# A change to a kernel

A Trainium2 kernel in raw Bass. Each change is traced through the code before it is run; then its result is given, and at the end why.

## The inputs

From the reference program:

~~~python
kernel_name = 'mk_prb_d1_jaxref_r8_e1c778'
~~~

The reference program's inputs, by name, type and shape:

~~~text
L0_attn_x: float32 [1, 1024, 256]
L0_attn_Wq: float32 [256, 256]
L0_attn_Wk: float32 [256, 256]
L0_attn_Wv: float32 [256, 256]
L0_attn_Wg: float32 [256, 16]
L0_attn_bg: float32 [16]
L0_attn_Wo: float32 [256, 256]
L0_attn_bo: float32 [256]
L0_ffn_W_q: float32 [256, 128]
L0_ffn_keys: float32 [2, 64, 64]
L0_ffn_down_embed: float32 [512, 256]
L0_ffn_up_embed: float32 [512, 256]
L0_ffn_gate_w: float32 [256, 1024]
L0_ffn_up_w: float32 [256, 1024]
L0_ffn_down_w: float32 [1024, 256]
~~~

## The kernel

This version passes the check below. Parts that the changes do not touch are left out, as marked.

~~~python
from contextlib import ExitStack
import concourse.bass as bass
from concourse import mybir
F32 = mybir.dt.float32
F32R = mybir.dt.float32r
BF16 = mybir.dt.bfloat16
U32 = mybir.dt.uint32
ALU = mybir.AluOpType
ACT = mybir.ActivationFunctionType
AX = mybir.AxisListType
P = 128
N_TOK = 1024
HID = 256
KC = HID // P
NT = N_TOK // P
NG = NT
HEADS = 16
D = HID // HEADS
E1 = D + 1
HG = 2
HPG = HEADS // HG
INTER = 1024
MC = INTER // P
NEXP = 512
EC = NEXP // P
NKEY = 64
TOPK = 8
NXI = NEXP // NKEY
EPS_DEN = 1e-6
EPS_LN = 1e-5
BETA_MIN, BETA_MAX = 0.8, 0.9995
MARK = -3.0e38
HALVES = 2
HT = N_TOK // HALVES
GPH = NG // HALVES
CPH = NT // HALVES
RANKED = 2
PIECES = 2 * MC + EC
HI, LO = 0, 1
PASSES = ((HI, HI), (HI, LO), (LO, HI))
CONST_PARTS = [("rankweight", TOPK), ("xno", NXI * TOPK), ("chunkcol", NT), ("ident", P), ("cos", NT * D), ("sin", NT * D),
               ("headrows", HG * P), ("causal", P), ("headblock", HPG * E1), ("keyno", NKEY * TOPK)]
def const_columns():
    at, out = 0, {}
    for name, n in CONST_PARTS:
        out[name] = (at, at + n)
        at += n
    return out, at
def build(nc, x, Wq, Wk, Wv, Wg, bg, Wo, bo, W_qr, keys, down_embed, up_embed, gate_w, up_w, down_w, consts, out):
# ... lines 50 to 53 left out
    def rows(w):
        return w.rearrange("(k p) n -> p k n", p=P)
    with ExitStack() as ctx:
        def sb(name, shape, dt=F32):
            return ctx.enter_context(nc.sbuf_tensor(name, shape, dt))
        def sem(name):
            return ctx.enter_context(nc.semaphore(name))
        bank = [ctx.enter_context(nc.psum_tensor(f"bank{i}", [P, 512], F32)) for i in range(8)]
# ... lines 62 to 70 left out
        early_p = act_p[:, :, :, :].rearrange("p s m n -> p s (m n)")
# ... lines 72 to 82 left out
        ROPES = 3
# ... lines 84 to 89 left out
        N_EARLY = KC * 2 * HID + KC * (HID + HEADS) + KC * P + 2 * 2 * NKEY
        early = sb("early", [P, N_EARLY])
        sc = early[:, 0:2048].rearrange("p (u s i n) -> p u s i n", u=2, s=2, i=4)
        WVG, WQR, KEYS, WQK = range(4)
        EARLY = ((KC, HID + HEADS), (KC, P), (2, 2 * NKEY), (KC, 2 * HID))
        def early_at(i):
            return sum(k * n for k, n in EARLY[:i])
        def early_w(i, part=None):
            k, n = EARLY[i]
            t = early if part is None else early_p[:, part]
            return t[:, early_at(i):early_at(i + 1)].rearrange("p (k n) -> p k n", k=k)
# ... lines 101 to 140 left out
        def con(name):
            a, b = cols[name]
            if b <= n_kept:
                return cst[:, a:b]
            if name == "ident":
                return yrank[:, 6:8, :].rearrange("p g n -> p (g n)")
            return recur[:, a - cols["cos"][0]:b - cols["cos"][0]] if b <= n_rope else brief[:, a - n_rope:b - n_rope]
        rdec = sb("rdec", [P, NT, HEADS])
        endcol = sb("endcol", [P, NT])
        enddec = sb("enddec", [P, HG, NT])
# ... lines 151 to 153 left out
        START = (4, 2)
        def steps(H, q):
            return [(H * CPH + cl, q - START[H] - 4 * cl) for cl in range(CPH)]
# ... lines 157 to 170 left out
        S = {n: sem(n) for n in names}
        block = ctx.enter_context(nc.Block())
        def group_cols(g, within=N_TOK):
            T, j = divmod(g % (2 * within // (2 * P)), 2)
            return slice(T * 2 * P + j, (T + 1) * 2 * P - 1 + j, 2)
        PLACES = PIECES + GPH
        def gate_place(u):
            return (u // MC) * PLACES + 2 * (u % MC)
        def h_place(v):
            return (v // EC) * PLACES + 2 * MC + v % EC
        def fin_place(g):
            return (g // GPH) * PLACES + PIECES + g % GPH
        def place_bank(n):
            return bank[3 + n] if n < 2 else bank[(n - 2) % 3]
        def wait_place_free(eng, n):
            if n < 5:
                return
            H, q = divmod(n - 3, PLACES)
            if q < 2 * MC and q % 2 == 0:
                eng.wait_ge(S["silu_ready"], H * MC + q // 2 + 1)
            elif q < 2 * MC:
                eng.wait_ge(S["mlp_ready"], H * MC + q // 2 + 1)
            elif q < PIECES:
                eng.wait_ge(S["h_ready"], H * EC + q - 2 * MC + 1)
            else:
                eng.wait_ge(S["fin_ready"], H * GPH + q - PIECES + 1)
        def stage_items():
            for w, dst in ((gate_w, gate_p), (up_w, up_p)):
                for k in range(KC):
                    yield w[k * P:(k + 1) * P, :], INTER, dst[:, :, k, :]
            for i in range(2):
                yield rows(down_w)[:, 4 * i:4 * i + 4, :], 1024, down_p[:, :, 4 * i:4 * i + 4, :].rearrange("p s m n -> p s (m n)")
            yield rows(up_embed), 1024, ue_p[:, :, :, :].rearrange("p s m n -> p s (m n)")
            yield rows(Wo), 512, wo_p[:, :, :, :].rearrange("p s m n -> p s (m n)")
        staged = list(stage_items())
        def wait_split(eng, w):
            eng.wait_ge(S[f"stage{w % 2}_lo"], w // 2 + 1)
        def split_weights(eng, ops, w):
            _src, n, dst = staged[w]
            eng.wait_ge(S["stage_hi"], w + 1)
            ops.tensor_tensor(dst[:, LO], stage[:, w % 2, 0:n], dst[:, HI].bitcast(F32), ALU.subtract).then_inc(S[f"stage{w % 2}_lo"], 1)
# ... lines 212 to 246 left out
        def tok_parts(c, unit, which):
            src = phi[:, c, which * HID + unit * P:which * HID + (unit + 1) * P].rearrange("p (h d) -> p h d", d=D)
            dst = qk_tok[:, which, unit * HPG:(unit + 1) * HPG, :, :]
            twice = src.unsqueeze(2).broadcast_to([P, HPG, 2, D])
            if which == 0:
                return twice, dst[:, :, 0:4:2, :], dst[:, :, 1:4:2, :]
            return twice, dst[:, :, 0:2, :], dst[:, :, 2:4, :]
        @block.gpsimd
        def _(pool):
# ... lines 256 to 262 left out
            def rotate(t):
                pool.wait_ge(S["ropeAB_ready"], 2 * t + 2)
                a, b = (z.rearrange("p (h s d) -> p h s d", s=2, d=D // 2) for z in (ropeA[:, t % ROPES], phi[:, t]))
                for s in range(2):
                    g.tensor_tensor(a[:, :, s, :], a[:, :, s, :], b[:, :, 1 - s, :], ALU.add).then_inc(S["rot_ready"], 1)
            def key_scale(t):
                pool.wait_ge(S["phi_ready"], t + 1)
                pool.wait_ge(S["rdec_ready"], 1)
                kk = phi[:, t, HID:2 * HID].rearrange("p (h d) -> p h d", d=D)
                g.tensor_tensor(kk, kk, rdec[:, t].unsqueeze(2).broadcast_to([P, HEADS, D]), ALU.mult).then_inc(S["kp_ready"], 1)
            def tok_lo(c, unit):
                pool.wait_ge(S["tok_hi"], 4 * c + 2 * unit + 2)
                for which in range(2):
                    twice, hi, lo = tok_parts(c, unit, which)
                    g.tensor_tensor(lo, twice, hi.bitcast(F32), ALU.subtract).then_inc(S["tok_lo"], 1)
            def act_lo(u):
                pool.wait_ge(S["act_hi"], u + 1)
                g.tensor_tensor(act_p[:, LO, u % MC, :], sil[:, u % 2], act_p[:, HI, u % MC, :].bitcast(F32), ALU.subtract).then_inc(S["act_lo"], 1)
            def pair_sums():
                for side in range(2):
                    pool.wait_ge(S["top_ready"], NG * side + NG)
                g.tensor_tensor(pair.rearrange("p g (a b) -> p g a b", b=TOPK),
                                top[:, 0].unsqueeze(3).broadcast_to([P, NG, TOPK, TOPK]),
                                top[:, 1].unsqueeze(2).broadcast_to([P, NG, TOPK, TOPK]), ALU.add).then_inc(S["pair_ready"], 1)
            def weight_exponents():
                pool.wait_ge(S["topi_ready"], 2 * NG)
                g.tensor_tensor(xw[:], route[:, 0, :, 0:NXI], top[:, 0, :, 0:1].broadcast_to([P, NG, NXI]), ALU.subtract).then_inc(S["wdif_ready"], 1)
                g.tensor_tensor(yw, yw, top[:, 1, :, 0:1].broadcast_to([P, NG, NKEY]), ALU.subtract).then_inc(S["wdif_ready"], 1)
            def pair_exponents():
                pool.wait_ge(S["marked_ready"], NG)
                g.tensor_tensor(pair, pair, pair8[:, :, 0:1].broadcast_to([P, NG, TOPK * TOPK]), ALU.subtract).then_inc(S["pdif_ready"], 1)
            def weigh_pairs():
                pool.wait_ge(S["chosen_ready"], 1)
                pool.wait_ge(S["pexp_ready"], 1)
                g.tensor_tensor(pair, pair, chosen, ALU.mult).then_inc(S["psel_ready"], 1)
                pool.wait_ge(S["xmatch_ready"], 1)
                pool.wait_ge(S["rowcount_ready"], 1)
                g.tensor_tensor(xmatch, xmatch, rowcount[:].unsqueeze(2).broadcast_to([P, NG, NXI, TOPK]), ALU.mult).then_inc(S["xmatchc_ready"], 1)
            def scale_xw():
                pool.wait_ge(S["xw_exp"], 1)
                pool.wait_ge(S["rtotal_ready"], 1)
                g.tensor_tensor(xw[:], xw[:], rtotal[:].unsqueeze(2).broadcast_to([P, NG, NXI]), ALU.mult).then_inc(S["xw_ready"], 1)
            def probabilities(q):
                b = q % GPH
                pool.wait_ge(S["prob0_ready"], q + 1)
                pool.wait_ge(S["yw_exp"], 1)
                g.tensor_tensor(prob[:, b], prob[:, b], yw[:, q].unsqueeze(1).broadcast_to([P, NXI, NKEY]), ALU.mult).then_inc(S["prob1_ready"], 1)
                pool.wait_ge(S["prob1_ready"], q + 1)
                pool.wait_ge(S["xw_ready"], 1)
                g.tensor_tensor(prob[:, b], prob[:, b], xw[:, q].unsqueeze(2).broadcast_to([P, NXI, NKEY]), ALU.mult).then_inc(S["prob_ready"], 1)
            pool.wait_ge(S["early_hi"], 1)
            at_v = slice(early_at(WVG), early_at(WVG + 1))
            g.tensor_tensor(early_p[:, LO, at_v], early[:, at_v], early_p[:, HI, at_v].bitcast(F32), ALU.subtract).then_inc(S["v_w_lo"], 1)
            split_weights(pool, g, 0)
            split_weights(pool, g, 2)
            pair_sums()
            weight_exponents()
            for t in range(NT):
                rotate(t)
                if t == 3:
                    pair_exponents()
                if t == 6:
                    key_scale(0)
            tok_lo(0, 0)
            tok_lo(0, 1)
            act_lo(0)
            key_scale(1)
            act_lo(1)
            for H in range(HALVES):
                for q in range(START[0] if H == 0 else 0, PIECES):
                    if q < 2 * MC and q % 2 == 1:
                        act_lo(H * MC + q // 2)
                    for c, step in steps(H, q):
                        if step == 0 and c + 2 < NT:
# ... lines 337 to 348 left out
                    if (H, q) in ((0, 15), (0, 19), (1, 1), (1, 3)):
                        T = 2 * H + (q % 15 >= 3)
                        pool.wait_ge(S[f"x_again{T}"], 16)
                        pool.wait_ge(S["bo_in"], 16)
                        g.tensor_tensor(fin[:, 2 * T:2 * T + 2], fin[:, 2 * T:2 * T + 2], bo_sb.unsqueeze(1).broadcast_to([P, 2, HID]), ALU.add).then_inc(S["xb_ready"], 1)
        @block.scalar
        def _(act):
            a = nc.scalar
            a.dma_start(con("ident"), consts[:, cols["ident"][0]:cols["ident"][1]]).then_inc(S["ident_in"], 16)
            def root(T):
                act.wait_ge(S["std_in"], T + 1)
                a.activation(std[:, 2 * T:2 * T + 2], std[:, 2 * T:2 * T + 2], ACT.Sqrt).then_inc(S["std_ready"], 1)
            root(0)
            act.wait_ge(S["ident_in"], 16)
            a.activation(identr[:], con("ident"), ACT.Copy).then_inc(S["identr_ready"], 1)
            root(1)
            root(2)
            def early_hi(i, j, when, count, event):
                act.wait_ge(S[when], count)
                at = slice(early_at(i), early_at(j))
                a.activation(early_p[:, HI, at], early[:, at], ACT.Copy).then_inc(S[event], 1)
            def xnT_hi(g):
                act.wait_ge(S["xnT_done"], g + 1)
                a.activation(xnT[:, HI, :, group_cols(g)], bank[g % 3][:, 0:2 * P].rearrange("p (k n) -> p k n", k=KC), ACT.Copy).then_inc(S["xnT_hi"], 1)
            def qrT_hi(half):
                act.wait_ge(S["qr_done"], half + 1)
                a.activation(qrT[:, HI, half * 512:half * 512 + 512], bank[3 + half][:], ACT.Copy).then_inc(S["qrT_hi"], 1)
            def copy_route(half):
                act.wait_ge(S["route_done"], half + 1)
                a.activation(route[:, half].rearrange("p g n -> p (g n)"), bank[(5, 3)[half]][:], ACT.Copy).then_inc(S["route_ready"], 1)
            def copy_v(t):
                act.wait_ge(S["v_done"], t + 1)
                b = bank[6 + t % 2]
                a.activation(v1[:, t, :, 0:D], b[:, 0:HID].rearrange("p (h d) -> p h d", d=D), ACT.Copy).then_inc(S["v_ready"], 1)
                a.activation(beta[:, t * HEADS:(t + 1) * HEADS], b[:, HID:HID + HEADS], ACT.Copy).then_inc(S["z_ready"], 1)
            def weights_hi(w):
                _src, n, dst = staged[w]
                act.wait_ge(S[f"stage{w % 2}_in"], 16 * (w // 2 + 1))
                a.activation(dst[:, HI], stage[:, w % 2, 0:n], ACT.Copy).then_inc(S["stage_hi"], 1)
            def tok_hi(c, unit):
                act.wait_ge(S["kp_ready"], c + 1)
                if c >= 1:
                    act.wait_ge(S["t_done"], 4 * (c - 1) + 2 * unit + 2)
                for which in range(2):
                    twice, hi, _lo = tok_parts(c, unit, which)
                    a.activation(hi, twice, ACT.Copy).then_inc(S["tok_hi"], 1)
            def silu(u):
                act.wait_ge(S["gate_done"], u + 1)
                if u >= 2:
                    act.wait_ge(S["act_lo"], u - 1)
                a.activation(sil[:, u % 2], place_bank(gate_place(u))[:], ACT.Silu).then_inc(S["silu_ready"], 1)
            def act_hi(u):
                act.wait_ge(S["mlp_ready"], u + 1)
                a.activation(act_p[:, HI, u % MC, :], sil[:, u % 2], ACT.Copy).then_inc(S["act_hi"], 1)
            xnT_hi(0)
            xnT_hi(1)
# ... lines 405 to 417 left out
            weights_hi(1)
            act.wait_ge(S["v1_ones"], 1)
            copy_v(0)
            copy_v(1)
# ... lines 422 to 430 left out
            for k in range(KC):
                act.wait_ge(S["deT_done"], k + 1)
                a.activation(deT[:, HI, k], bank[(4, 5)[k]][:], ACT.Copy).then_inc(S["deT_hi"], 1)
            act.wait_ge(S["zb_ready"], 1)
            a.activation(beta, beta, ACT.Exp, scale=-1.0).then_inc(S["zexp_ready"], 1)
            weights_hi(3)
            for t in range(NT):
                act.wait_ge(S["rot_ready"], 2 * t + 2)
                a.activation(phi[:, t], ropeA[:, t % ROPES], ACT.Relu).then_inc(S["feat_in"], 1)
                a.activation(ropeA[:, t % ROPES], ropeA[:, t % ROPES], ACT.Exp).then_inc(S["feat_in"], 1)
                if t == 2:
                    act.wait_ge(S["wdif_ready"], 2)
                    a.activation(xw[:], xw[:], ACT.Exp).then_inc(S["xw_exp"], 1)
                    a.activation(yw, yw, ACT.Exp).then_inc(S["yw_exp"], 1)
                if t == 5:
                    act.wait_ge(S["pdif_ready"], 1)
                    a.activation(pair, pair, ACT.Exp).then_inc(S["pexp_ready"], 1)
            tok_hi(0, 0)
            tok_hi(0, 1)
            silu(0)
            silu(1)
            act_hi(0)
            act_hi(1)
            def copy_round(c, r):
                act.wait_ge(S["t_done"], 4 * c + r + 1)
                if c >= 1:
                    act.wait_ge(S["s_done"], 4 * (c - 1) + 2 * (r // 2) + 2)
                if c == CPH and r == 0:
                    act.wait_ge(S["fin_done"], GPH)
                a.activation(qk4[:, r], bank[5][:].rearrange("p (w i n) -> p w i n", w=2, i=2), ACT.Copy).then_inc(S["t_ready_act"], 1)
            def copy_qT(c):
                act.wait_ge(S["qT_done"], c)
                a.activation(qT, bank[7][:, 0:HID].rearrange("p (k n) -> p k n", k=HG), ACT.Copy).then_inc(S["qT_ready"], 1)
            def yT_hi(c):
                act.wait_ge(S["yT_done"], c + 1)
                at = (c % CPH) * P
                a.activation(yT[:, HI, :, at:at + P], bank[7][:, 0:HID].rearrange("p (k n) -> p k n", k=HG), ACT.Copy).then_inc(S["yT_hi"], 1)
            def coef_hi(g):
                act.wait_ge(S["coefprod_ready"], g + 1)
                if g % GPH >= 2:
                    act.wait_ge(S["fin_done"], g - 1)
                a.activation(coef[:, g % 2, HI], hT[:, :, group_cols(g, HT)], ACT.Copy).then_inc(S["coef_hi"], 1)
            def attention(H, q):
                for c, step in steps(H, q):
                    if step == 0:
                        copy_round(c, 0)
                    if step == 2:
                        copy_round(c, 2)
                    if step == 4 and c >= 1:
                        copy_qT(c)
                    if step == 6:
                        yT_hi(c)
                for c, step in steps(H, q):
                    if step in (1, 3) and c + 1 < NT:
                        tok_hi(c + 1, step // 2)
            for H in range(HALVES):
                for q in range(START[0] if H == 0 else 0, PIECES):
                    if q < 2 * MC and q % 2 == 0:
                        silu(H * MC + q // 2)
                    elif q >= 2 * MC:
                        v = H * EC + q - 2 * MC
                        act.wait_ge(S["h_done"], v + 1)
                        if v == 0:
                            act.wait_ge(S["yrank_steps"], 4 * (NG // RANKED))
                        a.activation(hT[:, v % EC, :], place_bank(h_place(v))[:], ACT.Silu).then_inc(S["h_ready"], 1)
                    attention(H, q)
                    if q < 2 * MC and q % 2 == 1:
                        act_hi(H * MC + q // 2)
                    if H == 0 and q in (4, 6, 8, 10):
                        weights_hi(2 + q // 2)
                attention(H, PIECES)
                for i in range(GPH):
                    coef_hi(H * GPH + i)
                    attention(H, PIECES + i + 1)
        @block.tensor
        def _(pe):
            t_ = nc.tensor
            def product(out_, pairs_):
                n = len(pairs_) * len(PASSES)
                i = 0
                for lhs, rhs in pairs_:
                    for a, b in PASSES:
                        mm = t_.matmul(out_, lhs(a), rhs(b), start=i == 0, stop=i == n - 1)
                        i += 1
                return mm
            def gate_or_up(u, w_p, n, event):
                m, half = u % MC, u // MC
                if u == 0:
                    pe.wait_ge(S["xnT_lo"], NG)
                    for w in ((0, 1) if w_p is gate_p else (2, 3)):
                        wait_split(pe, w)
                wait_place_free(pe, n)
                product(place_bank(n)[:], [(lambda s, k=k: w_p[:, s, k, m * P:(m + 1) * P], lambda s, k=k: xnT[:, s, k, half * HT:(half + 1) * HT])
                                           for k in range(KC)]).then_inc(S[event], 1)
            PRELUDE = {t: (u, w_p, gate_place(u) + i, ("gate_done", "up_done")[i])
                       for t, (u, i, w_p) in zip((3, 4, 5, 6), ((0, 0, gate_p), (0, 1, up_p), (1, 0, gate_p), (1, 1, up_p)))}
            pe.wait_ge(S["identr_ready"], 1)
            def transpose_xn(g):
                pe.wait_ge(S["xn_ready"], g + 1)
                if g >= 3:
                    pe.wait_ge(S["xnT_lo"], g - 2)
                for k in range(KC):
                    mm = t_.transpose(bank[g % 3][:, k * P:(k + 1) * P], xn[:, g % 2, k * P:(k + 1) * P], ident)
                mm.then_inc(S["xnT_done"], 1)
            def queries(half):
                pe.wait_ge(S["route_w_lo"], 1)
                pe.wait_ge(S["xnT_lo"], 4 * half + 4)
                product(bank[3 + half][:], [(lambda s, k=k: early_w(WQR, s)[:, k, :], lambda s, k=k: xnT[:, s, k, half * 512:half * 512 + 512])
                                            for k in range(KC)]).then_inc(S["qr_done"], 1)
            def routing(half):
                pe.wait_ge(S["qrT_lo"], half + 1)
                for i in range(4):
                    c = (4 * half + i) * P
                    mm = product(bank[(5, 3)[half]][:, i * P:(i + 1) * P], [(lambda s: qrT[:, s, c:c + P], lambda s: early_w(KEYS, s)[:, half, :])])
                mm.then_inc(S["route_done"], 1)
            def v_and_z(t):
                if t == 0:
                    pe.wait_ge(S["v_w_lo"], 1)
                if t % 2 == 0:
                    pe.wait_ge(S["xnT_lo"], t + 2)
                if t >= 2:
                    pe.wait_ge(S["z_ready"], t - 1)
                product(bank[6 + t % 2][:, 0:HID + HEADS], [(lambda s, k=k: xnT[:, s, k, t * P:(t + 1) * P], lambda s, k=k: early_w(WVG, s)[:, k, :])
                                                            for k in range(KC)]).then_inc(S["v_done"], 1)
# ... lines 555 to 576 left out
            for t in range(NT):
                if t >= 2:
                    pe.wait_ge(S["ropeAB_ready"], 2 * (t - 1))
                product(bank[6 + t % 2][:], [(lambda s, k=k: xnT[:, s, k, t * P:(t + 1) * P], lambda s, k=k: early_w(WQK, s)[:, k, :])
                                             for k in range(KC)]).then_inc(S["qk_done"], 1)
                if t == 1:
                    pe.wait_ge(S["beta_ready"], 1)
                    pe.wait_ge(S["deT_lo"], KC)
                    t_.transpose(bank[5][:, 0:P], beta, ident).then_inc(S["betaT_done"], 1)
                if t in PRELUDE:
                    gate_or_up(*PRELUDE[t])
                if t == 4:
                    pe.wait_ge(S["rdecT_ready"], 1)
                    t_.transpose(bank[5][:, 0:P], decT, ident).then_inc(S["rdec_done"], 1)
                    pe.wait_ge(S["consts_in"], 48)
                    for hg in range(HG):
                        mm = t_.matmul(bank[5][:, P + hg * NT:P + (hg + 1) * NT], con("headrows")[:, hg * P:(hg + 1) * P], endcol[:], start=True, stop=True)
                    mm.then_inc(S["enddec_done"], 1)
            def down_embed_products(v):
                e, half = v % EC, v // EC
                n = h_place(v)
                wait_place_free(pe, n)
                if v == 0:
                    pe.wait_ge(S["deT_lo"], KC)
                product(place_bank(n)[:], [(lambda s, k=k: deT[:, s, k, e * P:(e + 1) * P], lambda s, k=k: xnT[:, s, k, half * HT:(half + 1) * HT])
                                           for k in range(KC)]).then_inc(S["h_done"], 1)
            def transpose_round(c, r):
                pe.wait_ge(S["tok_lo"], 4 * c + 2 * (r // 2) + 2)
                if c == 0 and r == 0:
                    pe.wait_ge(S["rdec_ready"], 1)
                    pe.wait_ge(S["enddec_ready"], 1)
                if r % 2 == 1:
                    pe.wait_ge(S["t_ready_act"], 2 * c + r // 2 + 1)
# ... lines 610 to 633 left out
            def chunk_update(c):
                if c == 0:
                    pe.wait_ge(S["ropeAB_ready"], 2 * NT)
                else:
                    pe.wait_ge(S["y_ready"], c)
                for hg in range(HG):
                    mm = t_.matmul(bank[6][:, hg * HPG * E1:(hg + 1) * HPG * E1], phi[:, c, HID + hg * P:HID + (hg + 1) * P],
                                   v1[:, c, hg * HPG:(hg + 1) * HPG, :].rearrange("p h e -> p (h e)"), start=True, stop=True)
                mm.then_inc(S["u_done"], 1)
            def q_transposes(c):
                pe.wait_ge(S["yT_lo"], c)
                if c >= 2:
                    pe.wait_ge(S["y_done"], c)
                for k in range(HG):
                    mm = t_.transpose(bank[7][:, k * P:(k + 1) * P], phi[:, c, k * P:(k + 1) * P], ident)
                mm.then_inc(S["qT_done"], 1)
            def y_transposes(c):
                pe.wait_ge(S["y_ready"], c + 1)
                if c >= 1:
                    pe.wait_ge(S["qT_ready"], c)
                for k in range(HG):
                    mm = t_.transpose(bank[7][:, k * P:(k + 1) * P], y[:, k * HPG:(k + 1) * HPG, :].rearrange("p h d -> p (h d)"), ident)
                mm.then_inc(S["yT_done"], 1)
# ... lines 657 to 674 left out
            def prob_transposes(g):
                pe.wait_ge(S["prob_ready"], g + 1)
                pe.wait_ge(S["beyond2_ready"], g // GPH + 1)
                if g % GPH >= 2:
                    pe.wait_ge(S["coefprod_ready"], g - 1)
                elif g % GPH == 0:
                    pe.wait_ge(S["sc_ready"], 4 * CPH * (g // GPH + 1))
                for e in range(EC):
                    mm = t_.transpose(bank[3 + g % 2][:, e * P:(e + 1) * P], prob[:, g % GPH, 2 * e:2 * e + 2, :].rearrange("p i j -> p (i j)"), ident)
                mm.then_inc(S["pT_done"], 1)
            def attention(H, q):
                for c, step in steps(H, q):
                    if step == 4:
                        scores(c, 1)
                        if c >= 1:
                            q_transposes(c)
                    if step == 5:
                        outputs(c)
                    if step == 6:
                        y_transposes(c)
                for c, step in steps(H, q):
                    if step in (0, 1, 3):
                        transpose_round(c, step)
                    if step == 2:
                        scores(c, 0)
                        transpose_round(c, 2)
                        if c < NT - 1:
                            chunk_update(c)
# ... lines 703 to 741 left out
        def _(dve):
            v = nc.vector
            def statistics(T):
                dve.wait_ge(S[f"x{T}_in"], 16)
                for g in (2 * T, 2 * T + 1):
                    v.bn_stats(stats[:, g, :], x_sb[:, g, :]).then_inc(S["stat_ready"], 1)
                for g in (2 * T, 2 * T + 1):
                    dve.wait_ge(S["stat_ready"], g + 1)
                    v.bn_aggr(mv[:, g, :], stats[:, g, :]).then_inc(S["aggr_ready"], 1)
                dve.wait_ge(S["aggr_ready"], 2 * T + 2)
                v.tensor_scalar(std[:, 2 * T:2 * T + 2], mv[:, 2 * T:2 * T + 2, 1], EPS_LN, None, ALU.add).then_inc(S["std_in"], 1)
            def xnT_lo(g):
                dve.wait_ge(S["xnT_hi"], g + 1)
                gc = group_cols(g)
                v.tensor_tensor(xnT[:, LO, :, gc], bank[g % 3][:, 0:2 * P].rearrange("p (k n) -> p k n", k=KC), xnT[:, HI, :, gc].bitcast(F32),
                                ALU.subtract).then_inc(S["xnT_lo"], 1)
            def qrT_lo(half):
                dve.wait_ge(S["qrT_hi"], half + 1)
                v.tensor_tensor(qrT[:, LO, half * 512:half * 512 + 512], bank[3 + half][:], qrT[:, HI, half * 512:half * 512 + 512].bitcast(F32),
                                ALU.subtract).then_inc(S["qrT_lo"], 1)
            statistics(0)
            statistics(1)
            for T in range(NG // 2):
# ... lines 765 to 767 left out
                for g in (2 * T, 2 * T + 1):
                    if g >= 2:
                        dve.wait_ge(S["xnT_done"], g - 1)
                    v.tensor_scalar(xn[:, g % 2, :], x_sb[:, g, :], mv[:, g, 0:1], rstd[:, g:g + 1], ALU.subtract, ALU.mult).then_inc(S["xn_ready"], 1)
                    if g >= 2:
                        xnT_lo(g - 2)
                if T + 2 < NG // 2:
                    statistics(T + 2)
            xnT_lo(NG - 2)
            xnT_lo(NG - 1)
            dve.wait_ge(S["route_w_hi"], 1)
            at = slice(early_at(WQR), early_at(WQK))
            v.tensor_tensor(early_p[:, LO, at], early[:, at], early_p[:, HI, at].bitcast(F32), ALU.subtract).then_inc(S["route_w_lo"], 1)
            dve.wait_ge(S["early_hi"], 2)
            at = slice(early_at(WQK), N_EARLY)
            v.tensor_tensor(early_p[:, LO, at], early[:, at], early_p[:, HI, at].bitcast(F32), ALU.subtract).then_inc(S["qk_w_lo"], 1)
            qrT_lo(0)
            qrT_lo(1)
            dve.wait_ge(S["consts_in"], 48)
            for dst, src in ((keyno[:].rearrange("p j b -> p (j b)"), "keyno"), (rankweight[:], "rankweight"), (causal[:], "causal"), (headblock[:], "headblock")):
                v.tensor_copy(dst, con(src)).then_inc(S["bf_consts"], 1)
            split_weights(dve, v, 1)
# ... lines 790 to 800 left out
            for k in range(KC):
                dve.wait_ge(S["deT_hi"], k + 1)
                v.tensor_tensor(deT[:, LO, k], bank[(4, 5)[k]][:], deT[:, HI, k].bitcast(F32), ALU.subtract).then_inc(S["deT_lo"], 1)
            def rope(t):
                dve.wait_ge(S["qk_done"], t + 1)
                if t >= ROPES:
                    dve.wait_ge(S["phi_ready"], t - ROPES + 1)
                if t == NT - 3:
                    dve.wait_ge(S["enddec_done"], 1)
                b = bank[6 + t % 2][:].rearrange("p (h d) -> p h d", d=D)
                for z, w in ((ropeA[:, t % ROPES], "cos"), (phi[:, t], "sin")):
                    v.tensor_tensor(z.rearrange("p (h d) -> p h d", d=D), b,
                                    con(w)[:, t * D:(t + 1) * D].unsqueeze(1).broadcast_to([P, 2 * HEADS, D]), ALU.mult).then_inc(S["ropeAB_ready"], 1)
            def feature(t):
                dve.wait_ge(S["feat_in"], 2 * t + 2)
                v.scalar_tensor_tensor(phi[:, t, :], ropeA[:, t % ROPES], 1.0, phi[:, t], ALU.min, ALU.add).then_inc(S["phi_ready"], 1)
            def mlp(u):
                dve.wait_ge(S["silu_ready"], u + 1)
                dve.wait_ge(S["up_done"], u + 1)
                v.tensor_tensor(sil[:, u % 2], sil[:, u % 2], place_bank(gate_place(u) + 1)[:], ALU.mult).then_inc(S["mlp_ready"], 1)
            def choose_pairs():
                dve.wait_ge(S["pair_ready"], 1)
                for g in range(NG):
                    v.max(pair8[:, g, :], pair[:, g, :]).then_inc(S["pair8_ready"], 1)
                for g in range(NG):
                    dve.wait_ge(S["pair8_ready"], g + 1)
                    v.match_replace(chosen[:, g, :], pair8[:, g, :], pair[:, g, :], MARK).then_inc(S["marked_ready"], 1)
                dve.wait_ge(S["topi_ready"], 2 * NG)
                v.tensor_copy(xi[:], topi[:, 0]).then_inc(S["xi_ready"], 1)
                v.tensor_copy(yi[:], topi[:, 1]).then_inc(S["xi_ready"], 1)
            def count_pairs():
                dve.wait_ge(S["marked_ready"], NG)
                v.tensor_scalar(chosen, chosen, MARK, None, ALU.is_equal).then_inc(S["chosen_ready"], 1)
                dve.wait_ge(S["chosen_ready"], 1)
                v.tensor_reduce(rowcount[:], chosen.rearrange("p g (a b) -> p g a b", b=TOPK), AX.X, ALU.add).then_inc(S["rowcount_ready"], 1)
            def match_x():
                dve.wait_ge(S["xi_ready"], 1)
                dve.wait_ge(S["phi_ready"], NT)
                v.tensor_tensor(xmatch, xi[:].unsqueeze(2).broadcast_to([P, NG, NXI, TOPK]),
                                con("xno").rearrange("p (i a) -> p i a", a=TOPK).unsqueeze(1).broadcast_to([P, NG, NXI, TOPK]), ALU.is_equal).then_inc(S["xmatch_ready"], 1)
            for t in range(NT):
                rope(t)
                if t == 0:
                    dve.wait_ge(S["zexp_ready"], 1)
                    v.tensor_scalar(beta, beta, 1.0, None, ALU.add).then_inc(S["zden_ready"], 1)
                    dve.wait_ge(S["zden_ready"], 1)
                    v.reciprocal(beta, beta).then_inc(S["zrec_ready"], 1)
                    dve.wait_ge(S["zrec_ready"], 1)
                    v.tensor_scalar(beta, beta, BETA_MIN, BETA_MAX, ALU.max, ALU.min).then_inc(S["beta_ready"], 1)
                if t == 2:
                    dve.wait_ge(S["betaT_done"], 1)
                    v.tensor_copy(betaT, bank[5][:, 0:P]).then_inc(S["betaT_ready"], 1)
                    dve.wait_ge(S["betaT_ready"], 1)
                    v.tensor_tensor_scan(decT, betaT, betaT, 1.0, ALU.mult, ALU.min).then_inc(S["decT_ready"], 1)
                    dve.wait_ge(S["decT_ready"], 1)
                    v.tensor_scalar(endcol[:], con("chunkcol"), decT[:, P - 1:P], None, ALU.mult).then_inc(S["endcol_ready"], 1)
                    dve.wait_ge(S["endcol_ready"], 1)
                    v.reciprocal(decT, decT).then_inc(S["rdecT_ready"], 1)
                if t == 5:
                    dve.wait_ge(S["rdec_done"], 1)
                    v.tensor_copy(rdec[:].rearrange("p t h -> p (t h)"), bank[5][:, 0:P]).then_inc(S["rdec_ready"], 1)
                    dve.wait_ge(S["enddec_done"], 1)
                    v.tensor_copy(enddec[:].rearrange("p k t -> p (k t)"), bank[5][:, P:P + HG * NT]).then_inc(S["enddec_ready"], 1)
                if t == 1:
                    split_weights(dve, v, 3)
                if t >= 2:
                    feature(t - 2)
                if t == 3:
                    choose_pairs()
                if t == 6:
                    count_pairs()
            feature(NT - 2)
            feature(NT - 1)
            mlp(0)
            mlp(1)
            def rank_y(n):
                gs = slice(n * RANKED, (n + 1) * RANKED)
                if n == 0:
                    dve.wait_ge(S["bf_consts"], 4)
                    dve.wait_ge(S["xi_ready"], 2)
                else:
                    dve.wait_ge(S["yrank_steps"], 4 * n)
                v.tensor_tensor(ymatch, yi[:, gs, :].unsqueeze(2).broadcast_to([P, RANKED, NKEY, TOPK]),
                                keyno[:].unsqueeze(1).broadcast_to([P, RANKED, NKEY, TOPK]), ALU.is_equal).then_inc(S["ymatch_ready"], 1)
                dve.wait_ge(S["ymatch_ready"], n + 1)
                ym = ymatch.rearrange("p g j b -> p (g j) b")
                v.tensor_tensor(ym, ym, rankweight[:].unsqueeze(1).broadcast_to([P, RANKED * NKEY, TOPK]), ALU.mult).then_inc(S["yrank_steps"], 1)
                dve.wait_ge(S["yrank_steps"], 4 * n + 1)
                y4 = yt4.rearrange("p g j b -> p (g j) b")
                v.tensor_tensor(y4, ym[:, :, 0:4], ym[:, :, 4:8], ALU.add).then_inc(S["yrank_steps"], 1)
                dve.wait_ge(S["yrank_steps"], 4 * n + 2)
                v.tensor_tensor(ym[:, :, 0:2], y4[:, :, 0:2], y4[:, :, 2:4], ALU.add).then_inc(S["yrank_steps"], 1)
                dve.wait_ge(S["yrank_steps"], 4 * n + 3)
                v.tensor_tensor(yrank[:, gs, :].rearrange("p g j -> p (g j)"), ym[:, :, 0], ym[:, :, 1], ALU.add).then_inc(S["yrank_steps"], 1)
            def sums():
                dve.wait_ge(S["psel_ready"], 1)
                v.tensor_reduce(rowsum[:], pair.rearrange("p g (a b) -> p g a b", b=TOPK), AX.X, ALU.add).then_inc(S["rowsum_ready"], 1)
                dve.wait_ge(S["rowsum_ready"], 1)
                v.tensor_reduce(total[:], rowsum[:], AX.X, ALU.add).then_inc(S["total_ready"], 1)
                dve.wait_ge(S["total_ready"], 1)
                v.scalar_tensor_tensor(beyond[:], xi[:], float(NXI), rowsum[:], ALU.is_ge, ALU.mult).then_inc(S["beyond_ready"], 1)
                v.reciprocal(rtotal[:], total[:]).then_inc(S["rtotal_ready"], 1)
                dve.wait_ge(S["beyond_ready"], 1)
                v.tensor_reduce(beyond1[:], beyond[:], AX.X, ALU.add).then_inc(S["beyond1_ready"], 1)
                dve.wait_ge(S["xmatchc_ready"], 1)
                v.tensor_reduce(xcount[:], xmatch, AX.X, ALU.add).then_inc(S["xcount_ready"], 1)
                dve.wait_ge(S["xcount_ready"], 1)
                v.tensor_scalar(xcount[:], xcount[:], -1.0, float(TOPK), ALU.mult, ALU.add).then_inc(S["xlimit_ready"], 1)
                dve.wait_ge(S["rtotal_ready"], 1)
                dve.wait_ge(S["beyond1_ready"], 1)
                v.tensor_tensor(beyond1[:], beyond1[:], rtotal[:], ALU.mult).then_inc(S["beyond1_ready"], 1)
            def prob_mask(g):
                dve.wait_ge(S["xlimit_ready"], 1)
                dve.wait_ge(S["yrank_steps"], 4 * (g // RANKED + 1))
                if g < GPH:
                    for w in (-2, -1):
                        wait_split(dve, len(staged) + w)
                else:
                    dve.wait_ge(S["pT_done"], g - GPH + 1)
                v.tensor_tensor(prob[:, g % GPH], yrank[:, g].unsqueeze(1).broadcast_to([P, NXI, NKEY]),
                                xcount[:, g].unsqueeze(2).broadcast_to([P, NXI, NKEY]), ALU.is_gt).then_inc(S["prob0_ready"], 1)
            def copy_round(c, r):
                dve.wait_ge(S["t_done"], 4 * c + r + 1)
                if c >= 1:
                    dve.wait_ge(S["s_done"], 4 * (c - 1) + 2 * (r // 2) + 2)
                v.tensor_copy(qk4[:, r], bank[5][:].rearrange("p (w i n) -> p w i n", w=2, i=2)).then_inc(S["t_ready_dve"], 1)
            def mask(c, unit):
                if unit == 0 and c >= 1:
                    dve.wait_ge(S["y_done"], c)
                for odd in range(2):
                    dve.wait_ge(S["s_done"], 4 * c + 2 * unit + odd + 1)
                    v.tensor_tensor(sc[:, unit, odd], bank[3 + odd][:].rearrange("p (i n) -> p i n", n=P),
                                    causal[:].unsqueeze(1).broadcast_to([P, 4, P]), ALU.mult).then_inc(S["sc_ready"], 1)
            def chunk_sum(c):
                dve.wait_ge(S["u_done"], c + 1)
                dve.wait_ge(S["enddec_ready"], 1)
                if c >= 1:
                    dve.wait_ge(S["state_ready"], 2 * c)
                for hg in range(HG):
                    v.scalar_tensor_tensor(upd[:, hg], bank[6][:, hg * HPG * E1:(hg + 1) * HPG * E1], enddec[:, hg, c:c + 1],
                                           headblock[:], ALU.mult, ALU.mult).then_inc(S["upd_ready"], 1)
            def advance_state(c):
                for hg in range(HG):
                    dve.wait_ge(S["upd_ready"], 2 * c + hg + 1)
                    if c == 0:
                        v.tensor_copy(state[:, hg], upd[:, hg]).then_inc(S["state_ready"], 1)
                    else:
                        v.scalar_tensor_tensor(state[:, hg], state[:, hg], enddec[:, hg, c:c + 1], upd[:, hg], ALU.mult, ALU.add).then_inc(S["state_ready"], 1)
            def normalise(c):
                yb = bank[6][:, 0:HEADS * E1].rearrange("p (h e) -> p h e", e=E1)
                dve.wait_ge(S["y_done"], c + 1)
                v.scalar_tensor_tensor(den[:], rdec[:, c, :], EPS_DEN, yb[:, :, D], ALU.mult, ALU.add).then_inc(S["den_ready"], 1)
                dve.wait_ge(S["den_ready"], c + 1)
                v.reciprocal(rden[:], den[:]).then_inc(S["rden_ready"], 1)
                dve.wait_ge(S["rden_ready"], c + 1)
                if c == 0:
                    dve.wait_ge(S["psel_ready"], 1)
                if c >= 1:
                    dve.wait_ge(S["yT_done"], c)
                v.tensor_tensor(y, yb[:, :, 0:D], rden[:].unsqueeze(2).broadcast_to([P, HEADS, D]), ALU.mult).then_inc(S["y_ready"], 1)
            def yT_lo(c):
                dve.wait_ge(S["yT_hi"], c + 1)
                at = (c % CPH) * P
                v.tensor_tensor(yT[:, LO, :, at:at + P], bank[7][:, 0:HID].rearrange("p (k n) -> p k n", k=HG), yT[:, HI, :, at:at + P].bitcast(F32),
                                ALU.subtract).then_inc(S["yT_lo"], 1)
            def finish(g):
                dve.wait_ge(S["fin_done"], g + 1)
                dve.wait_ge(S["xb_ready"], g // 2 + 1)
                v.tensor_tensor(fin[:, g], place_bank(fin_place(g))[:, 0:HID], fin[:, g], ALU.add).then_inc(S["fin_ready"], 1)
            def coef_product(g):
                dve.wait_ge(S["pT_done"], g + 1)
                dve.wait_ge(S["h_ready"], (g // GPH + 1) * EC)
                hg_ = hT[:, :, group_cols(g, HT)]
                v.tensor_tensor(hg_, bank[3 + g % 2][:].rearrange("p (e n) -> p e n", n=P), hg_, ALU.mult).then_inc(S["coefprod_ready"], 1)
            def coef_lo(g):
                dve.wait_ge(S["coef_hi"], g + 1)
                if g % GPH >= 2:
                    dve.wait_ge(S["fin_done"], g - 1)
                v.tensor_tensor(coef[:, g % 2, LO], hT[:, :, group_cols(g, HT)], coef[:, g % 2, HI].bitcast(F32), ALU.subtract).then_inc(S["coef_lo"], 1)
            def attention(H, q):
                for c, step in steps(H, q):
                    if step == 4:
                        mask(c, 1)
                    if step == 5:
                        normalise(c)
                        if c < NT - 1:
                            advance_state(c)
                    if step == 6:
                        yT_lo(c)
                for c, step in steps(H, q):
                    if step == 1:
                        copy_round(c, 1)
                    if step == 3:
                        copy_round(c, 3)
                    if step == 2:
                        mask(c, 0)
                        if c < NT - 1:
                            chunk_sum(c)
            match_x()
            for H in range(HALVES):
                for q in range(START[0] if H == 0 else 0, PIECES):
                    if q < 2 * MC and q % 2 == 1:
                        mlp(H * MC + q // 2)
                    attention(H, q)
                    if H == 0:
                        if q in (4, 6, 8, 10):
                            split_weights(dve, v, 2 + q // 2)
                        if q in (6, 7, 15, 16):
                            rank_y((6, 7, 15, 16).index(q))
                        if q == 9:
                            sums()
                        if q in (12, 13, 16, 17):
                            prob_mask((12, 13, 16, 17).index(q))
                    elif q in (2, 4, 6, 8):
                        prob_mask(GPH + q // 2 - 1)
                attention(H, PIECES)
                dve.wait_ge(S["prob_ready"], (H + 1) * GPH)
                dve.wait_ge(S["beyond1_ready"], 2)
                v.tensor_tensor(prob[:, :, NXI - 1, NKEY - 1], prob[:, :, NXI - 1, NKEY - 1], beyond1[:, H * GPH:(H + 1) * GPH], ALU.add).then_inc(S["beyond2_ready"], 1)
                coef_product(H * GPH)
                for g in range(H * GPH, (H + 1) * GPH):
                    coef_lo(g)
# ... lines 1023 to 1030 left out
    def put(name, a):
        lo, hi = cols[name]
        c[:, lo:hi] = np.broadcast_to(np.asarray(a, np.float32).reshape(-1 if np.ndim(a) == 1 else P, *([] if np.ndim(a) == 1 else [-1])), (P, hi - lo))
# ... lines 1034 to 1049 left out
_INS = ["L0_attn_x", "L0_attn_Wq", "L0_attn_Wk", "L0_attn_Wv", "L0_attn_Wg", "L0_attn_bg", "L0_attn_Wo", "L0_attn_bo",
        "L0_ffn_W_q", "L0_ffn_keys", "L0_ffn_down_embed", "L0_ffn_up_embed", "L0_ffn_gate_w", "L0_ffn_up_w", "L0_ffn_down_w"]
def kernel(**inputs):
# ... lines 1053 to 1057 left out
    for name in _INS:
        a = np.ascontiguousarray(inputs[name])
        arrays[name] = a
        args.append(nc.dram_tensor(name, a.shape, mybir.dt.from_np(a.dtype), kind="ExternalInput").ap())
    arrays["constants"] = constants()
    args.append(nc.dram_tensor("constants", arrays["constants"].shape, F32, kind="ExternalInput").ap())
    out = nc.dram_tensor("out", (1, N_TOK, HID), F32, kind="ExternalOutput").ap()
# ... lines 1065 to 1068 left out
~~~

## The check

Each version is built for the chip and then run in the instruction-level simulator with its race detector on. The run must end, and the outputs must be finite and agree with the reference within bounds. A version can fail by a data race, a semaphore race, a deadlock, NaN or inf, wrong values, a read of memory that it has not written, or a refusal by the build. The simulator fills memory that was never written with NaN and refuses most reads of bytes that still belong to an earlier tile. The race detector takes semaphore waits and drains, with what follows from them, as order. Queue order serves between TensorE's matmuls and transposes, except in the row-tile case below; on another engine it does not order a compute instruction's write after an earlier compute instruction's read, whatever the distance. It also counts as data races, when nothing orders them, two engines on one PSUM bank and 32-partition quadrant, reads included; two matmuls from different row tiles of one tiling mode into one bank and quadrant; and two Pool instructions in which different Q7 cores both read or both write the same 16 partitions, the cores being counted from each operand's start partition. A wait on an engine's compute instruction covers its earlier compute instructions. Most reads of SBUF or PSUM bytes last written under another tensor's name are refused, padding included.

## Change 1, to the kernel above

~~~diff
--- before.py
+++ after.py
@@ -310,6 +310,9 @@
                 pool.wait_ge(S["prob1_ready"], q + 1)
                 pool.wait_ge(S["xw_ready"], 1)
                 g.tensor_tensor(prob[:, b], prob[:, b], xw[:, q].unsqueeze(2).broadcast_to([P, NXI, NKEY]), ALU.mult).then_inc(S["prob_ready"], 1)
+            pool.wait_ge(S["route_w_hi"], 1)
+            at = slice(early_at(WQR), early_at(WQK))
+            g.tensor_tensor(early_p[:, LO, at], early[:, at], early_p[:, HI, at].bitcast(F32), ALU.subtract).then_inc(S["route_w_lo"], 1)
             pool.wait_ge(S["early_hi"], 1)
             at_v = slice(early_at(WVG), early_at(WVG + 1))
             g.tensor_tensor(early_p[:, LO, at_v], early[:, at_v], early_p[:, HI, at_v].bitcast(F32), ALU.subtract).then_inc(S["v_w_lo"], 1)
@@ -321,10 +324,12 @@
                 rotate(t)
                 if t == 3:
                     pair_exponents()
+                if t == 4:
+                    key_scale(0)
+                if t == 5:
+                    tok_lo(0, 0)
                 if t == 6:
-                    key_scale(0)
-            tok_lo(0, 0)
-            tok_lo(0, 1)
+                    tok_lo(0, 1)
             act_lo(0)
             key_scale(1)
             act_lo(1)
@@ -442,11 +447,12 @@
                     act.wait_ge(S["wdif_ready"], 2)
                     a.activation(xw[:], xw[:], ACT.Exp).then_inc(S["xw_exp"], 1)
                     a.activation(yw, yw, ACT.Exp).then_inc(S["yw_exp"], 1)
+                if t == 4:
+                    tok_hi(0, 0)
+                    tok_hi(0, 1)
                 if t == 5:
                     act.wait_ge(S["pdif_ready"], 1)
                     a.activation(pair, pair, ACT.Exp).then_inc(S["pexp_ready"], 1)
-            tok_hi(0, 0)
-            tok_hi(0, 1)
             silu(0)
             silu(1)
             act_hi(0)
@@ -485,15 +491,22 @@
                         tok_hi(c + 1, step // 2)
             for H in range(HALVES):
                 for q in range(START[0] if H == 0 else 0, PIECES):
+                    first = (H, q) == (0, START[0])
+                    if first:
+                        attention(H, q)
                     if q < 2 * MC and q % 2 == 0:
                         silu(H * MC + q // 2)
                     elif q >= 2 * MC:
                         v = H * EC + q - 2 * MC
                         act.wait_ge(S["h_done"], v + 1)
                         if v == 0:
+                            act.wait_ge(S["psel_ready"], 1)
+                            act.wait_ge(S["rowsum_ready"], 1)
+                        if v == 2:
                             act.wait_ge(S["yrank_steps"], 4 * (NG // RANKED))
                         a.activation(hT[:, v % EC, :], place_bank(h_place(v))[:], ACT.Silu).then_inc(S["h_ready"], 1)
-                    attention(H, q)
+                    if not first:
+                        attention(H, q)
                     if q < 2 * MC and q % 2 == 1:
                         act_hi(H * MC + q // 2)
                     if H == 0 and q in (4, 6, 8, 10):
@@ -585,7 +598,7 @@
                     t_.transpose(bank[5][:, 0:P], beta, ident).then_inc(S["betaT_done"], 1)
                 if t in PRELUDE:
                     gate_or_up(*PRELUDE[t])
-                if t == 4:
+                if t == 3:
                     pe.wait_ge(S["rdecT_ready"], 1)
                     t_.transpose(bank[5][:, 0:P], decT, ident).then_inc(S["rdec_done"], 1)
                     pe.wait_ge(S["consts_in"], 48)
@@ -775,9 +788,6 @@
                     statistics(T + 2)
             xnT_lo(NG - 2)
             xnT_lo(NG - 1)
-            dve.wait_ge(S["route_w_hi"], 1)
-            at = slice(early_at(WQR), early_at(WQK))
-            v.tensor_tensor(early_p[:, LO, at], early[:, at], early_p[:, HI, at].bitcast(F32), ALU.subtract).then_inc(S["route_w_lo"], 1)
             dve.wait_ge(S["early_hi"], 2)
             at = slice(early_at(WQK), N_EARLY)
             v.tensor_tensor(early_p[:, LO, at], early[:, at], early_p[:, HI, at].bitcast(F32), ALU.subtract).then_inc(S["qk_w_lo"], 1)
@@ -839,6 +849,11 @@
                 v.tensor_tensor(xmatch, xi[:].unsqueeze(2).broadcast_to([P, NG, NXI, TOPK]),
                                 con("xno").rearrange("p (i a) -> p i a", a=TOPK).unsqueeze(1).broadcast_to([P, NG, NXI, TOPK]), ALU.is_equal).then_inc(S["xmatch_ready"], 1)
             for t in range(NT):
+                if t == 4:
+                    dve.wait_ge(S["rdec_done"], 1)
+                    dve.wait_ge(S["enddec_done"], 1)
+                    v.tensor_copy(rdec[:].rearrange("p t h -> p (t h)"), bank[5][:, 0:P]).then_inc(S["rdec_ready"], 1)
+                    v.tensor_copy(enddec[:].rearrange("p k t -> p (k t)"), bank[5][:, P:P + HG * NT]).then_inc(S["enddec_ready"], 1)
                 rope(t)
                 if t == 0:
                     dve.wait_ge(S["zexp_ready"], 1)
@@ -856,23 +871,17 @@
                     v.tensor_scalar(endcol[:], con("chunkcol"), decT[:, P - 1:P], None, ALU.mult).then_inc(S["endcol_ready"], 1)
                     dve.wait_ge(S["endcol_ready"], 1)
                     v.reciprocal(decT, decT).then_inc(S["rdecT_ready"], 1)
-                if t == 5:
-                    dve.wait_ge(S["rdec_done"], 1)
-                    v.tensor_copy(rdec[:].rearrange("p t h -> p (t h)"), bank[5][:, 0:P]).then_inc(S["rdec_ready"], 1)
-                    dve.wait_ge(S["enddec_done"], 1)
-                    v.tensor_copy(enddec[:].rearrange("p k t -> p (k t)"), bank[5][:, P:P + HG * NT]).then_inc(S["enddec_ready"], 1)
                 if t == 1:
                     split_weights(dve, v, 3)
                 if t >= 2:
                     feature(t - 2)
                 if t == 3:
                     choose_pairs()
-                if t == 6:
-                    count_pairs()
             feature(NT - 2)
             feature(NT - 1)
             mlp(0)
             mlp(1)
+            count_pairs()
             def rank_y(n):
                 gs = slice(n * RANKED, (n + 1) * RANKED)
                 if n == 0:
@@ -1001,16 +1010,17 @@
                 for q in range(START[0] if H == 0 else 0, PIECES):
                     if q < 2 * MC and q % 2 == 1:
                         mlp(H * MC + q // 2)
+                    if H == 0:
+                        if q in (9, 12, 14, 17):
+                            rank_y((9, 12, 14, 17).index(q))
+                        if q == 13:
+                            sums()
                     attention(H, q)
                     if H == 0:
-                        if q in (4, 6, 8, 10):
-                            split_weights(dve, v, 2 + q // 2)
-                        if q in (6, 7, 15, 16):
-                            rank_y((6, 7, 15, 16).index(q))
-                        if q == 9:
-                            sums()
-                        if q in (12, 13, 16, 17):
-                            prob_mask((12, 13, 16, 17).index(q))
+                        if q in (5, 7, 8, 11):
+                            split_weights(dve, v, 4 + (5, 7, 8, 11).index(q))
+                        if q in (15, 16, 18, 19):
+                            prob_mask((15, 16, 18, 19).index(q))
                     elif q in (2, 4, 6, 8):
                         prob_mask(GPH + q // 2 - 1)
                 attention(H, PIECES)
~~~

### Trace

1. The hunks in order.
- Pool head: the WQR..WQK low split (`early`, `early_p`) now runs there, with `route_w_hi` and `route_w_lo`.
- Pool loop: `key_scale(0)` at t=4, `tok_lo(0,0)` at t=5, `tok_lo(0,1)` at t=6.
- ACT loop: `tok_hi(0,0)` and `tok_hi(0,1)` at t=4.
- ACT main loop: `attention(0,4)` before `silu(2)`; v=0 waits `psel_ready` and `rowsum_ready`, v=2 waits `yrank_steps`>=16.
- PE: the rdec transpose and headrows matmuls (bank 5) move from t=4 to t=3.
- DVE: the route split is removed; the rdec and enddec copies go before `rope(4)`; `count_pairs` goes after `mlp(1)`.
- DVE main loop: `rank_y` at 9, 12, 14, 17 and `sums` at 13, before attention; splits at 5, 7, 8, 11; masks at 15, 16, 18, 19.

2. Route split. Columns: WVG 544, WQR 256, KEYS 256, so the slice is 544:1056. The operands are SBUF only, legal on Pool. `route_w_lo` still gets one increment, and the PE waits for 1 in `queries`. Do later overwrites of `early` wait for this Pool read? `sc` covers `early` 0:2048. `mask` waits `s_done`, a PE signal issued after `queries`, which waited `route_w_lo`. Closed. `act_p` rewrites come after `mlp_ready`, which follows `up_done` and thus the same PE history.

3. Can Pool stall at `route_w_hi` before giving `v_w_lo`? That would need ACT to issue the route high half after a step that waits, directly or through other engines, for what Pool gives later, such as `qrT_hi(0)` or `copy_v(0)`. `early_hi` calls lie in lines 405 to 417 or 422 to 430, left out. The printed lines show no such cycle; its position stays unknown.

4. PE at t=3. `qk` t=3 waits `ropeAB_ready`>=4, given by `rope(1)`. `PRELUDE[3]` writes place 0 (bank 3) and waits splits 0 and 1, both issued before the rope loops. Then `pe.wait_ge(S["rdecT_ready"], 1)` is met by DVE t=2. Bank 5 0:128 was read by the betaT copy, and `betaT_ready` is waited before the scan, so `rdecT_ready` covers that read. The route and deT users of bank 5 precede `deT_lo`>=2, waited at t=1.

5. DVE at t=4 waits `rdec_done` and `enddec_done` before either bank 5 read. PE t=3 needs nothing from `rope(4)`, so no cycle. Both signals precede the reads, so PE is not writing bank 5 beside DVE. The next PE write there, `transpose_round(0,0)`, waits `rdec_ready` and `enddec_ready`. `rope(5)` overwriting the constants still has its `enddec_done` wait.

6. Early token parts. Pool t=4: `rotate(4)` needs `ropeAB_ready`>=10, then `key_scale(0)` needs `phi_ready`>=1 (DVE t=2) and `rdec_ready` (DVE t=4). ACT t=4 has consumed `rot_ready`>=10, then waits `kp_ready`>=1. Pool t=5: `rotate(5)` needs `rope(5)`, which waits `phi_ready`>=3, from `feature(2)` in DVE t=4, needing `feat_in`>=6 from ACT t=2. Then `tok_lo(0,0)` needs `tok_hi`>=2 and `tok_lo(0,1)` needs 4. ACT t=5 needs `rot_ready`>=12, issued by Pool before `tok_lo(0,0)`. No cycle. For t=7, `rope(7)` needs `phi_ready`>=5, from `feature(4)` at DVE t=6, and `feature(4)` needs ACT t=4's `feat_in`, issued before `tok_hi`. Closed.

7. Does `qk_tok` overlay something alive at t=4 to 7? Its 2048 columns are declared in lines left out. The former place was after `rot_ready`>=16, so an overlay on the rope tables or `ropeA` would now race. No printed line shows one. Key scaling writes only `phi[:,0]`, whose ropes and feature are finished by `phi_ready`>=1.

8. ACT hoist at q=4. `copy_round(0,0)` waits `t_done`>=1; PE needs `tok_lo`>=2 and the rdec signals. PE's gate(2) uses place 4, under 5, so it waits for no silu. `silu(2)` follows. No cycle.

9. `count_pairs` after `mlp(1)`: `mlp(1)` needs `up_done`>=2 (PE t=6) and `silu(1)`, and ACT before that needs `pdif_ready`, from `marked_ready`, not from counting. `weigh_pairs` needs `chosen_ready`, `rowcount_ready` and `xmatch_ready`, all issued by DVE before its main loop. At q=9 `normalise(0)` still waits `psel_ready`.

10. Splits. ACT highs for w=4..7 stand at q=4, 6, 8, 10; DVE lows at 5, 7, 8, 11. Reloading the stage for w=6 needs low 4 (q=5), and w=7 needs low 5 (q=7). ACT q=8 and q=10 therefore do not wait on later DVE pieces. `prob_mask(0)` at 15 waits `stage0_lo`>=4 and `stage1_lo`>=4, issued at 8 and 11.

11. Late `sums` (13) and masks (15, 16, 18, 19) against Pool, whose calls lie in lines 337 to 348. If Pool sits in `scale_xw` at q=10, DVE 13 needs `mlp(6)`, hence `silu(6)`, hence `act_lo`>=5, given by Pool at q=9. If Pool sits in `probabilities(0)` from q=12, DVE 15 needs `silu(7)`, hence `act_lo`>=6 (Pool q=11), and rounds of c=2 only. If `probabilities(1)` holds Pool at 14, DVE 16 needs `scores(2,1)`, which PE issues before `transpose_round(3,0)`. Masks 2 and 3 need tokens of c=3, due at Pool 13 and 15. These placements do not lock; a much earlier one for `scale_xw` would, unseen.

12. `rank_y(0)` at 9, (1) at 12, (2) at 14, (3) at 17: each waits `yrank_steps`>=4n, and masks wait 4, 4, 8, 8. Mask 0 at 15 has 12 steps. `xlimit_ready` comes at 13. Satisfied.

13. Weakened hT guard. v=0 and v=1 (q=16, 17) now wait only for the pair readers: `psel_ready` covers Pool's read of `pair` and `chosen`, and `rowsum_ready` covers DVE's read of `pair` and its earlier `chosen` reads. ymatch and yt4 would have to lie in slots 2 and 3, guarded by 16 steps before v=2. The layout is left out, but the split by slot matches buffer sizes: pair 512 columns, ymatch 512 in bf16 pairs. ACT q=18 waits DVE q=17, which needs only `attention(0,16)` and earlier. No lock.

14. Weighing. Every printed wait is satisfiable and every printed buffer keeps an ordering chain. The riskiest new access is the early `tok_hi` write into `qk_tok`, ordered after `key_scale(0)` by `act.wait_ge(S["kp_ready"], c + 1)`; next is the hT write at v=0, closed by the `rowsum_ready` wait. What remains is hidden overlay, with a race the likeliest failure and a lock second. The forecast is a pass.

Verdict before the run: it passes the check (chance of passing: 73 in 100).

### Result

The version passed the check.

## Why change 1 passed

A near version failed with a data race:

~~~text
PsumBankConflict: PSUM bank conflict (core 0): DVE READ(bank5) and the earlier PE WRITE(bank5) both use PSUM bank 5, partitions 0-31, and nothing orders them: the earlier instruction is PE instruction #142 and engine DVE is only synchronized with PE instructions through #140.
Prior Instruction I-891 :  PE Matmult out=[dt.float32@bank5_set+136:[[512, 128], [1, 8]]] in=[dt.float32@endcol_set:[[8, 128], [1, 8]], dt.float32@phi_set+2688:[[4096, 128], [1, 128]]] start_tensor_calc=True stop_tensor_calc=True tile_size=(128, 128) tile_position=(0, 0)  update:S[enddec_done]++1
[cut]
~~~

From that version to this one:

~~~diff
--- before.py
+++ after.py
@@ -852,6 +852,6 @@
                 if t == 4:
                     dve.wait_ge(S["rdec_done"], 1)
+                    dve.wait_ge(S["enddec_done"], 1)
                     v.tensor_copy(rdec[:].rearrange("p t h -> p (t h)"), bank[5][:, 0:P]).then_inc(S["rdec_ready"], 1)
-                    dve.wait_ge(S["enddec_done"], 1)
                     v.tensor_copy(enddec[:].rearrange("p k t -> p (k t)"), bank[5][:, P:P + HG * NT]).then_inc(S["enddec_ready"], 1)
                 rope(t)
~~~

The easiest break is the bank 5 hand-over at the new t=4 place. PE writes `rdec` columns 0:128 by transpose, then two `headrows` matmuls fill 128:136 and 136:144, all in bank 5.

`rdec_done` covers only the transpose. `dve.wait_ge(S["enddec_done"], 1)`, placed before the first `v.tensor_copy`, makes both matmuls finish before DVE reads any column.

The near version has that wait after the `rdec` copy. Its message names a DVE read of bank 5 against PE #142, the matmul writing at `bank5_set+136` with `update:S[enddec_done]++1`, and says DVE is synchronized only through #140. #140 is then likely the transpose. The columns are disjoint; the bank and quadrant are not.

In the kernel before the change the copies had that same late order, but stood at t == 5 after `rope(t)`. `rope(5)` already ran `if t == NT - 3: dve.wait_ge(S["enddec_done"], 1)`. Moving the copies ahead of `rope(4)` lost that cover.

The rule, that two engines on one PSUM bank and quadrant must be ordered, reads included, comes from the check's text and the message. The Trainium skill's "PSUM — Partial Sum Buffer" page agrees and reports the collision on trn2. A chip run was not run.

The trace in hindsight. The forecast was right. Step 5 decided it: both signals are waited "before either bank 5 read", so PE is not writing beside DVE. It did not note that the old order leaned on `rope(5)`. Step 14 ranked `tok_hi` into `qk_tok` as the riskiest access, while the near run fell on bank 5.

Steps 3, 7, 11 and 13 rested on left-out lines: the place of the route high half, the `qk_tok` layout, the Pool calls and the `hT` overlay, where "ymatch 512 in bf16 pairs" was a guess. The pass settles for the simulator that none of these races or locks, but does not show the layouts.

To carry over. When copies out of a PSUM bank move ahead of a call, check whether a wait inside that call was what ordered them after every write of another engine to the same bank and quadrant, disjoint columns included.
